# A change to a kernel

A Trainium2 kernel in raw Bass. Each change is traced through the code before it is run; then its result is given, and at the end why.

## The inputs

From the reference program:

~~~python
kernel_name = 'mk_gnn_preln_d4_gnn_r16_1fc772'
~~~

The reference program's inputs, by name, type and shape:

~~~text
x: float32 [6250, 128]
src: int32 [206250]
dst: int32 [206250]
edge_attr_64: float32 [206250, 64]
edge_type_8: int32 [206250]
edge_type_9: int32 [206250]
edge_weight: float32 [206250]
edge_weight1: float32 [206250, 1]
L0_gnn_weight: float32 [8, 128, 128]
L0_gnn_gate_weight: float32 [8, 128, 1]
L1_gnn_We1: float32 [64, 128]
L1_gnn_be1: float32 [128]
L1_gnn_We2: float32 [128, 128]
L1_gnn_be2: float32 [128]
L1_gnn_Wt: float32 [1, 128]
L1_gnn_bt: float32 [128]
L1_gnn_Wn1: float32 [256, 128]
L1_gnn_bn1: float32 [128]
L1_gnn_Wn2: float32 [128, 128]
L1_gnn_bn2: float32 [128]
L2_gnn_W_msg: float32 [128, 128]
L2_gnn_b_msg: float32 [128]
L2_gnn_edge_embed: float32 [9, 128]
L2_gnn_W_ih: float32 [384, 128]
L2_gnn_W_hh: float32 [384, 128]
L2_gnn_b_ih: float32 [384]
L2_gnn_b_hh: float32 [384]
L3_gnn_W1: float32 [128, 128]
L3_gnn_b1: float32 [128]
L3_gnn_W2: float32 [128, 128]
L3_gnn_b2: float32 [128]
L3_gnn_W3: float32 [128, 128]
L3_gnn_b3: float32 [128]
~~~

## The kernel

This version passes the check below. Parts that the changes do not touch are left out, as marked.

~~~python
import concourse.bass as bass
from concourse import mybir
from contextlib import ExitStack
F32 = mybir.dt.float32
I32 = mybir.dt.int32
ALU = mybir.AluOpType
ACT = mybir.ActivationFunctionType
AXX = mybir.AxisListType.X
P = 128
N = 6250
E = 206250
D = 128
NT = -(-N // P)
NP = NT * P
J = 4
CH = J * P
NB = 4
ROUNDS = -(-E // (CH * NB))
NC = ROUNDS * NB
EP = NC * CH
COLS = EP // P
W = 64
ACCW = NP + W
R = 8
NTYPE = 9
TP = 16
EC = 64
EPS = 1e-5
GD = 8
GROUPS = NP // GD
GPR = 8
GROUNDS = GROUPS // GPR
GW = NT * GD
HALF = 256
HALVES = -(-NP // HALF)
GPH = HALF // GD
PLANES = 3
PAIRS = 4
BANKS = 4
PIECES = 7
PT = NT // PIECES
# ... lines 42 to 48 left out
def bass_gnn(nc, A):
    root = ExitStack()
    with root:
# ... lines 52 to 60 left out
        def sbuf(stack, name, shape, dt=F32):
            return stack.enter_context(nc.sbuf_tensor(name, shape, dt))
# ... lines 63 to 82 left out
        dst_rel = sbuf(edge_scope, "dst_rel", [P, COLS])
        src_idx = sbuf(edge_scope, "src_idx", [P, COLS], I32)
        meta = sbuf(edge_scope, "meta", [1, NC, 2], I32)
        iota_w = sbuf(edge_scope, "iota_w", [P, W])
# ... lines 87 to 96 left out
        def norm_vector(dve, s, h, extra_scale=None):
            nc.vector.tensor_reduce(mean[:, :], x[:, :, :], AXX, ALU.add).then_inc(s["summed"], 1)
            dve.wait_ge(s["summed"], 1)
            nc.vector.tensor_scalar(mean[:, :], mean[:, :], 1.0 / D, None, ALU.mult).then_inc(s["mean"], 1)
# ... lines 101 to 109 left out
            nc.vector.tensor_scalar(var[:, :], ssq[:, :], 1.0 / D, EPS, ALU.mult, ALU.add).then_inc(s["var"], 1)
# ... lines 111 to 113 left out
            if extra_scale is not None:
                nc.vector.tensor_tensor(rstd[:, :], rstd[:, :], extra_scale[:, :], ALU.mult).then_inc(s["rstd"], 1)
                dve.wait_ge(s["rstd"], 2)
            for k in range(PIECES):
                dve.wait_ge(s["relu"], k + 1)
                nc.vector.tensor_tensor(h[:, piece(k), :], h[:, piece(k), :],
                                        rstd[:, piece(k)].unsqueeze(2).to_broadcast([P, PT, D]),
                                        ALU.mult).then_inc(s["h"], 1)
# ... lines 122 to 133 left out
        def window_products(rows, onehot, win, counts, onehot_b):
            for j in range(J):
                last = nc.tensor.matmul(win[:, 0:W], rows[:, j, :], onehot[:, j, :],
                                        start=(j == 0), stop=(j == J - 1))
            for j in range(J if counts is not None else 0):
                last = nc.tensor.matmul(win[0:TP, W:2 * W], counts[:, j, :], onehot_b[:, j, :],
                                        start=(j == 0), stop=(j == J - 1))
            return last
        def window_tensor(pe, s, c, rows, onehot, win, counts=None, onehot_b=None):
            pe.wait_ge(s["onehot"], c + 1)
            window_products(rows, onehot, win, counts, onehot_b).then_inc(s["window"], 1)
        def more_windows_tensor(pe, s, q, span, rows, onehot, win, counts=None, onehot_b=None):
            with pe.If(span > W - 1):
                with pe.Fori(0, span >> 6):
                    n = pe.snap(q, min_val=0, max_val=1 << 24)
                    pe.wait_ge(s["x_onehot"], n + 1)
                    window_products(rows, onehot, win, counts, onehot_b).then_inc(s["x_window"], 1)
                    pe.reg_add(q, q, 1)
        def one_hot(c, w, onehot):
            return nc.vector.scalar_tensor_tensor(
                onehot[:, :, :], dst_rel[:, bass.ds(c * J, J)].unsqueeze(2).to_broadcast([P, J, W]),
                neg_w[:, bass.ds(w, 1)], iota_w[:, :].unsqueeze(1).to_broadcast([P, J, W]),
                ALU.add, ALU.is_equal)
        def weigh(c, onehot, weight):
# ... lines 158 to 173 stand in the diff
                                        win[0:TP, W:2 * W], ALU.add)
            return nc.vector.tensor_tensor(acc[:, bass.ds(at, W)], acc[:, bass.ds(at, W)],
                                           win[:, 0:W], ALU.add)
        def close_window(dve, s, q, first, c, least, span, onehot, win, weight=None, onehot_b=None):
            dve.wait_ge(s["added"], c + 1)
            dve.wait_ge(s["window"], c + 1)
            add_window(least, win, onehot_b is not None).then_inc(s["added"], 1)
            with dve.If(span > W - 1):
                dve.reg_mov(first, least)
                with dve.Fori(1, (span >> 6) + 1) as w:
                    n = dve.snap(q, min_val=0, max_val=1 << 24)
                    if onehot_b is not None:
                        one_hot(c, w, onehot_b)
                    made = one_hot(c, w, onehot)
                    made.then_inc(s["x_made"], 1)
                    dve.wait_ge(s["x_made"], n + 1)
                    if weight is not None:
                        weigh(c, onehot, weight).then_inc(s["x_weighed"], 1)
                        dve.wait_ge(s["x_weighed"], n + 1)
                    dve.reg_add(first, first, W)
                    dve.sem_inc(s["x_onehot"], 1)
                    dve.wait_ge(s["x_window"], n + 1)
                    at = dve.snap(first, min_val=0, max_val=NP)
                    add_window(at, win, onehot_b is not None).then_inc(s["x_added"], 1)
# ... lines 198 to 204 stand in the diff
        weights_in = [root.enter_context(nc.semaphore("weights_in"))]
        seen = [112]
        def weights_seen(more_of):
            seen.append(seen[-1] + more_of)
            return seen[-2]
        def gathers():
            passes.append(len(passes) * 16 * J * ROUNDS)
            return passes[-1]
        def round_meta(eng, regs, first_chunk):
            eng.load(regs, meta[0:1, bass.ds(first_chunk, len(regs) // 2), :].rearrange("a c k -> a (c k)"))
            v = [eng.snap(r, min_val=0, max_val=NP - 1) for r in regs]
            return v[0::2], v[1::2]
        def load_flag(eng, s, reg):
            eng.sem_inc(s["begun"], 1)
            eng.load([reg], more[0:1, 0:1])
            return eng.snap(reg, min_val=0, max_val=1)
        with ExitStack() as l0:
            weight0 = sbuf(l0, "weight0", [P, COLS])
            idx8 = sbuf(l0, "idx8", [P, COLS], I32)
            keys = sbuf(l0, "keys", [P, COLS, 2])
            group_at = sbuf(l0, "group_at", [P, GROUPS, 2])
            iota_lo = sbuf(l0, "iota_lo", [P, P], BF16)
            iota_hi = sbuf(l0, "iota_hi", [P, GW], F16)
            record = sbuf(l0, "record", [1, ROUNDS, 3, GPR], I32)
            w0 = sbuf(l0, "w0", [P, R * D])
            g0 = sbuf(l0, "g0", [P, R])
            with ExitStack() as st:
                dst_rows = sbuf(st, "dst_rows", [ROUNDS, NB * J, P], I32)
                rel = sbuf(st, "rel", [P, COLS], I32)
                low_t = sbuf(st, "low_t", [ROUNDS, 2, NB * J])
# ... lines 235 to 248 left out
                dst_cols = sbuf(st, "dst_cols", [P, NC, J], I32)
                both = (square[:, :, :, :].rearrange("p a t d -> p (a t d)")[:, 0:NC * 2].bitcast(I32)
                        .rearrange("p (c k) -> p c k", k=2))
                low = sbuf(st, "low", [ROUNDS, NB, 2], I32)
                high = sbuf(st, "high", [ROUNDS, NB], I32)
                s_rows, s_cols, s_src, s_rel, s_x, s_w = (sem(st, f"in_{n}") for n in
                                                          ("rows", "cols", "src", "rel", "x", "w"))
                s_low, s_high, s_span, s_meta_out, s_meta_in, s_base_in, s_ready, s_id, s_neg = (
                    sem(st, f"setup_{n}") for n in
                    ("low", "high", "span", "meta_out", "meta_in", "base_in", "ready", "id", "neg"))
# ... lines 259 to 264 left out
                def _(sp):
# ... lines 266 to 277 left out
                    sp.dma_start(both, A["meta"].unsqueeze(0).to_broadcast([P, NC, 2])).then_inc(s_base_in, 16)
# ... lines 279 to 283 left out
                    for k, rows in enumerate((tiles_lo, tiles_hi)):
                        sp.dma_start(rows[:, :], A["tiles"][k:k + 1, :].to_broadcast([GP, COLS])).then_inc(s_tile_in, 16)
                    sp.wait_ge(s_gout, 2)
                    sp.dma_start(A["groups"].rearrange("(r a) b -> r a b", a=2), gout[:, :, :]).then_inc(s_g_out, 16)
# ... lines 288 to 293 left out
                def _(act):
# ... lines 295 to 298 left out
                    act.dma_start(weight0[:, :], A["weight_cols"]).then_inc(s_w, 16)
# ... lines 300 to 332 left out
                def _(dve):
# ... lines 334 to 345 left out
                    nc.vector.scalar_tensor_tensor(idx8[:, :], src_idx[:, :], float(R), rel[:, :],
                                                   ALU.mult, ALU.add).then_inc(s_ready, 1)
# ... lines 348 to 356 left out
                    nc.vector.scalar_tensor_tensor(keys[:, :, 0], part_b[:, :], float(P), part_a[:, :],
                                                   ALU.mult, ALU.add).then_inc(s_parts, 1)
# ... lines 359 to 362 left out
                    nc.vector.scalar_tensor_tensor(keys[:, :, 1], part_a[:, :], float(GD), part_b[:, :],
                                                   ALU.mult, ALU.add).then_inc(s_parts, 1)
                    dve.wait_ge(s_tile_in, 32)
                    dve.wait_ge(s_id, 13)
                    for k in range(GB):
# ... lines 368 to 370 left out
                        nc.vector.scalar_tensor_tensor(hit[:, :], tiles_lo[:, :], edge_hi[:, k:k + 1], hit[:, :],
                                                       ALU.is_le, ALU.mult).then_inc(s_hit, 1)
                        dve.wait_ge(s_hit, 5 * k + 2)
                        for to, weight_of in ((glast, up), (gfirst, down)):
                            nc.vector.tensor_tensor(scratch_t[:, :], hit[:, :], weight_of[:, :], ALU.mult).then_inc(s_hit, 1)
                            dve.wait_ge(s_hit, 5 * k + (3 if to is glast else 4))
                            nc.vector.tensor_reduce(to[:, k:k + 1], scratch_t[:, :], AXX, ALU.max).then_inc(s_hits, 1)
                            dve.wait_ge(s_hits, 2 * k + (1 if to is glast else 2))
                        nc.vector.memset(scratch_t[:, 0:1], 0.0).then_inc(s_hit, 1)
                    nc.vector.tensor_scalar(gfirst[:, :], gfirst[:, :], -1.0, float(COLS), ALU.mult, ALU.add).then_inc(s_parts, 1)
# ... lines 381 to 389 left out
            with ExitStack() as st:
# ... lines 391 to 403 left out
                def _(dve):
                    norm_vector(dve, s, h)
                    for t in steps:
# ... lines 407 to 409 left out
                        for k in range(2):
                            last = nc.vector.tensor_tensor(
# ... lines 412 to 414 left out
                        last.then_inc(s_out, 1)
                @block.scalar
                def _(act):
                    norm_scalar(act, s, h)
                    for t in range(NT + 1):
                        if t < NT:
# ... lines 421 to 423 left out
                            nc.scalar.activation(hT[:, t % 2, :], pT[:, t % 2, 0:P], ACT.Copy).then_inc(s_hT, 1)
# ... lines 425 to 456 left out
            def make_pair(key, lo_hot, hi_hot):
                nc.vector.tensor_scalar(lo_hot, iota_lo[:, :], key[:, 0:1], None, ALU.is_equal)
                return nc.vector.tensor_scalar(hi_hot, iota_hi[:, :], key[:, 1:2], None, ALU.is_equal)
            def group_keys(at, size, g, key):
                return nc.vector.tensor_tensor(key, keys[:, bass.ds(at, size), :],
                                               group_at[:, bass.ds(g, 1), :].to_broadcast([P, size, 2]),
                                               ALU.subtract)
            def take_keys(dve, s, g, k, first, key):
                dve.wait_ge(s["made"], g + 1)
                group_keys(first, PAIRS, g, key[:, k % 2, :, :]).then_inc(s["keyed"], 1)
            def group_vector(dve, s, r, t, g, k, first, more_tiles, key, lo_hot, hi_hot):
                half = k % 2
                dve.wait_ge(s["keyed"], g + 1)
                dve.wait_ge(s["taken"], g + 1)
                for j in range(PAIRS):
                    last = make_pair(key[:, half, j, :], lo_hot[:, half * PAIRS + j, :], hi_hot[:, half * PAIRS + j, :])
                last.then_inc(s["made"], 1)
                with dve.If(more_tiles > 0):
                    dve.reg_mov(t, first + PAIRS)
                    with dve.Fori(0, more_tiles):
# ... lines 477 to 484 left out
            def group_tensor(pe, s, r, g, k, more_tiles, bank, lo_hot, hi_hot):
                def product(slot, start, stop):
                    return nc.tensor.matmul(bank, lo_hot[:, slot, :], hi_hot[:, slot, :], start=start, stop=stop)
                half = k % 2
                pe.wait_ge(s["flushed"], g + 1)
                pe.wait_ge(s["made"], g + 3)
                for j in range(PAIRS - 1):
                    product(half * PAIRS + j, j == 0, False)
                with pe.If(more_tiles > 0):
                    with pe.Fori(0, more_tiles):
# ... lines 495 to 497 left out
                        pe.reg_add(r, r, 1)
                product(half * PAIRS + PAIRS - 1, False, True).then_inc(s["taken"], 1)
            def load_record(eng, regs, o, groups=True):
                at = 0 if groups else 2
                eng.load(regs[at * GPR:], record[0:1, bass.ds(o, 1), at:3, :].rearrange("a b c d -> a (b c d)"))
                v = [eng.snap(r, min_val=0, max_val=COLS - PAIRS) for r in regs[:GPR]] if groups else None
                m = [eng.snap(r, min_val=0, max_val=COLS) for r in regs[GPR:2 * GPR]] if groups else None
                c = [eng.snap(r, min_val=0, max_val=NP - 1) for r in regs[2 * GPR:]]
                return v, m, c[0::2], c[1::2]
# ... lines 507 to 513 stand in the diff
                block_out = [h[:, :, :].bitcast(BF16),
                             type_mem[:, 0:NP].bitcast(BF16).rearrange("p (t d) -> p t d", d=HALF)]
                excess = sbuf(st, "excess", [P, 2, GW], BF16)
                limit = sbuf(st, "limit", [P, 1])
                win = psum(st, "e0_win")
                banks = psum(st, "e0_banks", [P, BANKS, BANK])
                s = {n: sem(st, f"e0_{n}") for n in WINDOW_SEMS +
                     ("taken", "made", "keyed", "flushed", "copied", "limit", "y_keyed", "y_made", "y_taken")}
                index_in = [sem(st, f"e0_index{b}") for b in range(NB)]
# ... lines 523 to 527 left out
                def _(sp):
                    def load(b, c):
                        sp.dma_start(staged[:, b, :], idx8[:, bass.ds(c * J, J)]).then_inc(index_in[b], 16)
                    for b in range(NB):
                        load(b, b)
                    with sp.Fori(1, ROUNDS) as o:
                        for b in range(NB):
                            sp.wait_ge(rows_in[b], base + 16 * J * o)
                            load(b, o * NB + b)
                @block.gpsimd
                def _(pool):
                    with pool.Fori(0, ROUNDS) as o:
                        for b in range(NB):
                            pool.wait_ge(index_in[b], 16 * o + 16)
                            pool.wait_ge(s["chunk_done"], o * NB + b + 1)
                            pool.sem_inc(s["begun"], 1)
                            for j in range(J):
                                pool.indirect_dma_start(
                                    rows[:, b, j, :], None, A["table0"],
                                    bass.IndirectOffsetOnAxis(ap=staged[:, b, j:j + 1], axis=0),
                                ).then_inc(rows_in[b], 16)
                @block.tensor
                def _(pe):
                    q = pe.alloc_register("e0_pe_q")
                    r = pe.alloc_register("e0_pe_r")
                    regs = [pe.alloc_register(f"e0_pe_m{k}") for k in range(3 * GPR)]
                    pe.reg_mov(q, 0)
                    pe.reg_mov(r, 0)
                    pe.sem_inc(s["taken"], 2)
                    def one_round(o, groups):
# ... lines 558 to 568 stand in the diff
                        one_round(o, False)
                @block.vector
                def _(dve):
                    q = dve.alloc_register("e0_dve_q")
                    first = dve.alloc_register("e0_dve_first")
                    r = dve.alloc_register("e0_dve_r")
                    t = dve.alloc_register("e0_dve_t")
                    regs = [dve.alloc_register(f"e0_dve_m{k}") for k in range(3 * GPR)]
                    nc.vector.memset(acc[:, :], 0.0).then_inc(s["cleared"], 1)
                    nc.vector.memset(limit[:, :], -256.0).then_inc(s["limit"], 1)
                    dve.wait_ge(s["cleared"], 1)
                    dve.wait_ge(s["limit"], 1)
                    dve.reg_mov(q, 0)
                    dve.reg_mov(r, 0)
# ... lines 583 to 606 stand in the diff
                        bank = banks[:, k % BANKS, 0:GW]
                        nc.scalar.activation(block_out[half][:, :, bass.ds(at, GD)],
                                             bank.rearrange("p (t d) -> p t d", d=GD), ACT.Copy).then_inc(s["copied"], 1)
                        nc.scalar.activation(excess[:, k % 2, :], bank, ACT.Relu, bias=limit[:, 0:1],
                                             accum_out=over[:, bass.ds(g, 1)]).then_inc(s["flushed"], 1)
                    def block_of(h, half, groups, before):
                        if before is not None:
# ... lines 614 to 619 stand in the diff
                        if cols == HALF:
                            act.dma_start(A["counts"][bass.ds(h, 1), :, :].rearrange("a p n -> (a p) n"),
                                          block_out[half].rearrange("p t d -> p (t d)")).then_inc(stored[half], 16)
                        else:
# ... lines 624 to 635 stand in the diff
            with ExitStack() as st:
                lo_hot = sbuf(st, "m_lo_hot", [P, 2 * PAIRS + 1, P], BF16)
                hi_hot = sbuf(st, "m_hi_hot", [P, 2 * PAIRS + 1, GW], BF16)
                key = sbuf(st, "m_key", [P, 3, PAIRS, 2])
                first_digit = sbuf(st, "first_digit", [P, GW], BF16)
                rest = sbuf(st, "rest", [P, GW])
                digits = [h[:, :, :].bitcast(BF16),
                          type_mem[:, 0:NP].bitcast(BF16).rearrange("p (t d) -> p t d", d=HALF)]
                top = sbuf(st, "top", [P, 1])
# ... lines 645 to 647 left out
                s = {n: sem(st, f"m_{n}") for n in
                     ("top", "row", "flag", "taken", "made", "keyed", "flushed", "split_a", "split_b", "split", "stored",
                      "y_keyed", "y_made", "y_taken", "begun")}
# ... lines 651 to 653 left out
                def _(sp):
# ... lines 655 to 657 left out
                    def store(h_at, cols, groups):
                        sp.wait_ge(s["split"], groups)
                        for k in range(2):
                            sp.dma_start(A["counts"][bass.ds(h_at + (k + 1) * HALVES, 1), :, :]
                                         .rearrange("a p (t d) -> (a p) t d", d=HALF)[:, :, 0:cols],
                                         digits[k][:, :, 0:cols]).then_inc(s["stored"], 16)
                    with sp.If(above > 0):
                        sp.sem_inc(s["stored"], 1)
                        with sp.Fori(0, NP // HALF) as b:
                            store(b, HALF, b * GPH + GPH)
                        store(NP // HALF, NP % HALF, GROUPS)
                        sp.wait_ge(s["stored"], HALVES * 32 + 1)
                @block.tensor
                def _(pe):
# ... lines 672 to 678 left out
                    with pe.If(above > 0):
                        pe.reg_mov(r, 0)
                        pe.sem_inc(s["taken"], 2)
                        with pe.Fori(0, GROUNDS) as o:
# ... lines 683 to 687 left out
                def _(dve):
# ... lines 689 to 712 left out
                    with dve.If(above > 0):
                        dve.reg_mov(r, 0)
                        dve.sem_inc(s["made"], 2)
# ... lines 716 to 733 left out
        with ExitStack() as st:
# ... lines 735 to 762 left out
            def _(pe):
                for q in range(QUADS):
                    if q >= 2:
                        pe.wait_ge(s_relu, q - 1)
                    for i, t in enumerate(quad(q)):
                        last = nc.tensor.transpose(pT[:, q % 2, i * P:(i + 1) * P],
                                                   acc[:, t * P:(t + 1) * P], ident[:, :])
                    last.then_inc(s_T, 1)
                pe.wait_ge(s["h"], PIECES)
                pe.wait_ge(s_w, 112)
                for q in range(QUADS + 1):
                    if q < QUADS:
                        if q >= 2:
                            pe.wait_ge(s_hT, q - 1)
                        for i, t in enumerate(quad(q)):
                            last = nc.tensor.transpose(pU[:, q % 2, i * P:(i + 1) * P], h[:, t, :], ident[:, :])
                        last.then_inc(s_U, 1)
                    if q >= 1:
# ... lines 781 to 784 left out
                        for i, t in enumerate(quad(u)):
                            last = nc.tensor.matmul(pO[:, u % 2, i * D:(i + 1) * D],
                                                    hT[:, u % 2, i * P:(i + 1) * P], wn1a[:, :],
                                                    start=True, stop=True)
                        last.then_inc(s_prod, 1)
            @block.scalar
            def _(act):
# ... lines 792 to 800 left out
                for q in range(QUADS):
# ... lines 802 to 805 left out
                    nc.scalar.activation(hT[:, q % 2, 0:n], pU[:, q % 2, 0:n], ACT.Copy).then_inc(s_hT, 1)
# ... lines 807 to 825 left out
        with ExitStack() as st:
            type_f = sbuf(st, "type_f", [P, COLS])
            type_i = sbuf(st, "type_i", [P, COLS], I32)
            rows = sbuf(st, "e1_rows", [P, NB, J, D])
            staged = sbuf(st, "e1_staged", [P, NB, J], I32)
            onehot = sbuf(st, "e1_onehot", [P, 2, J, W])
            onehot_b = sbuf(st, "e1_onehot_b", [P, 2, J, W], BF16)
# ... lines 833 to 840 left out
            win = psum(st, "e1_win")
# ... lines 842 to 844 left out
            s = {n: sem(st, f"e1_{n}") for n in WINDOW_SEMS +
# ... lines 846 to 869 left out
            def _(sp):
                def load(b, c, o):
                    if o is not None:
                        sp.wait_ge(rows_in[b], base + 16 * J * o)
                    sp.dma_start(staged[:, b, :], src_idx[:, bass.ds(c * J, J)]).then_inc(index_in[b], 16)
# ... lines 875 to 885 left out
            def _(pool):
                def gather(b, c, o, first):
# ... lines 888 to 890 left out
                    pool.sem_inc(s["begun"], 1)
# ... lines 892 to 902 left out
            def _(pe):
# ... lines 904 to 909 left out
                def step(c, b, edge):
# ... lines 911 to 927 left out
                    if live(c - 2, edge):
# ... lines 929 to 931 left out
                        for j in range(J):
                            last = nc.tensor.matmul(p3[:, (b - 2) % 2, j * P:(j + 1) * P],
                                                    ef[:, (b - 2) % 2, j * P:(j + 1) * P], wn1b[:, :],
                                                    start=True, stop=True)
                        last.then_inc(s["p3"], 1)
# ... lines 937 to 940 left out
            def _(act):
# ... lines 942 to 946 left out
                def step(c, b, edge):
                    if not edge or c + NB - 1 < NC:
# ... lines 949 to 951 left out
                    if live(c, edge):
# ... lines 953 to 955 left out
                        nc.scalar.activation(tw[:, b % 2, :], time_in[:, b % NB, :], ACT.Sigmoid,
                                             bias=cols1[:, 3:4], scale=cols1[:, 2:3]).then_inc(s["tw"], 1)
# ... lines 958 to 962 left out
                    if live(c - 2, edge):
                        act.wait_ge(s["z"], c - 1)
                        if not edge or c - 2 >= 2:
                            act.wait_ge(s["chunk_done"], c - 3)
# ... lines 967 to 970 left out
                with act.Fori(0, (NC - NB) // SPR - 1) as o:
                    for b in range(SPR):
                        step(o * SPR + NB + b, NB + b, False)
                for c in range(NC - SPR, NC + LAG):
                    step(c, c, True)
            @block.vector
            def _(dve):
                q = dve.alloc_register("e1_dve_q")
                first = dve.alloc_register("e1_dve_first")
                regs = [dve.alloc_register(f"e1_dve_m{k}") for k in range(2 * SPR)]
                nc.vector.memset(acc[:, :], 0.0).then_inc(s["cleared"], 1)
                nc.vector.memset(typeT[:, :], 0.0).then_inc(s["cleared"], 1)
                dve.wait_ge(s["type_in"], 16)
                nc.vector.tensor_scalar(type_f[:, :], type_i[:, :], 0.0, float(NTYPE - 1),
                                        ALU.max, ALU.min).then_inc(s["cleared"], 1)
                dve.wait_ge(s["cleared"], 3)
                dve.reg_mov(q, 0)
                dve.sem_inc(s["added"], 1)
                dve.reg_mov(q, 0)
                m = []
                def load_meta(first_chunk):
                    m[:] = round_meta(dve, regs, first_chunk)
                def step(c, b, edge):
                    if live(c - 2, edge):
                        k = (b - 2) % 2
                        nc.vector.tensor_tensor(
# ... lines 997 to 1003 stand in the diff
                        if not edge or c - 1 >= 2:
                            dve.wait_ge(s["p3"], c - 2)
                        k = (b - 1) % 2
                        nc.vector.scalar_tensor_tensor(ef[:, k, :], p2[:, k, :], cols1[:, 1:2], tw[:, k, :],
                                                       ALU.add, ALU.mult).then_inc(s["ef"], 1)
                    if live(c - 3, edge):
                        least, span = (v[summed(c, b, edge)] for v in m)
                        k = (b - 3) % 2
                        close_window(dve, s, q, first, c - 3, least, span, onehot[:, k, :, :], win,
                                     onehot_b=onehot_b[:, k, :, :])
                    if live(c - 2, edge):
# ... lines 1015 to 1017 left out
                        dve.wait_ge(rows_in[slot], base + (c - 2 - slot) * (16 * J // NB) + 16 * J)
                        if not edge or c - 2 >= 2:
                            dve.wait_ge(s["msg"], c - 3)
                        nc.vector.tensor_tensor(z[:, k, :], p3[:, k, :],
                                                rows[:, (b - 2) % NB, :, :].rearrange("p j d -> p (j d)"),
                                                ALU.add).then_inc(s["z"], 1)
                run_steps(dve, step, load_meta)
        with ExitStack() as st:
# ... lines 1026 to 1032 left out
            def _(pe):
# ... lines 1034 to 1036 left out
                for q in range(QUADS):
                    if q >= 2:
                        pe.wait_ge(s_x, q - 1)
                    for i, t in enumerate(quad(q)):
                        to = pO[:, q % 2, i * D:(i + 1) * D]
                        nc.tensor.matmul(to, acc[:, t * P:(t + 1) * P], wn2[:, :], start=True, stop=False)
                        last = nc.tensor.matmul(to, typeT[:, t * P:(t + 1) * P], bn2_row[:, :], start=False, stop=True)
                    last.then_inc(s_O, 1)
# ... lines 1045 to 1067 left out
        def split_scalar(act, s, parts, source, at, size, count, gap):
            dst = [parts[k][:, bass.ds(at, size), :] for k in range(3)]
            nc.scalar.activation(dst[0], source, ACT.Copy).then_inc(s["part"], 1)
            act.wait_ge(s["rest"], 2 * count + 1)
            nc.scalar.activation(dst[1], gap, ACT.Copy).then_inc(s["part"], 1)
            act.wait_ge(s["rest"], 2 * count + 2)
            nc.scalar.activation(dst[2], gap, ACT.Copy).then_inc(s["part"], 1)
        def split_vector(dve, s, parts, source, at, size, count, gap):
            dve.wait_ge(s["part"], 3 * count + 1)
            nc.vector.tensor_tensor(gap, source, parts[0][:, bass.ds(at, size), :], ALU.subtract).then_inc(s["rest"], 1)
            dve.wait_ge(s["part"], 3 * count + 2)
            nc.vector.tensor_tensor(gap, gap, parts[1][:, bass.ds(at, size), :], ALU.subtract).then_inc(s["rest"], 1)
# ... lines 1080 to 1136 left out
        def product(pe, s, above, loaded, ring, digit_ring, parts, sums, c, k, tiles, self_loops):
            width = tiles * P
            def tile_products(block, i, t, start=False, stop=False):
# ... lines 1140 to 1143 left out
                for part in range(3):
                    last = nc.tensor.matmul(to, parts[part][:, bass.ds(t, 1), :], counts,
# ... lines 1146 to 1148 left out
            for j in range(PIECES):
                pe.wait_ge(loaded[j], c * 16 + 16)
                if j == PIECES - 1:
                    with pe.If(above > 0):
                        with pe.Fori(1, PLANES) as plane:
                            with pe.Fori(0, PIECES) as m:
                                n = (c * (PLANES - 1) + plane - 1) * PIECES + m
                                pe.wait_ge(s["d_loaded"], n * 16 + 16)
                                for i in range(PT):
                                    last = tile_products(digit_ring, i, m * PT + i)
                                last.then_inc(s["d_used"], 1)
                for i in range(PT):
                    t = j * PT + i
                    last = tile_products(ring[:, j, :, :, :], i, t, t == 0, t == NT - 1)
                last.then_inc(s["used"], 1)
# ... lines 1164 to 1168 left out
        with ExitStack() as l2:
            parts = [sbuf(l2, f"parts2{k}", [P, NT, D], BF16)[:, :, :] for k in range(3)]
            split_all("split2", parts)
            with ExitStack() as st:
# ... lines 1173 to 1214 left out
                def _(pe):
                    above = product_setup(pe, s)
                    pe.wait_ge(weights_in[0], 112)
                    def step(c, k, tiles, before):
# ... lines 1219 to 1230 left out
                        for i in range(before):
                            last = nc.tensor.transpose(pT[:, i * P:(i + 1) * P],
                                                       held[:, (k + 1) % 2, i, :], ident[:, :])
                        last.then_inc(s["MT"], 1)
                        pe.wait_ge(s["mh"], u + 1)
                        for i in range(before):
# ... lines 1237 to 1246 left out
                            last = nc.tensor.matmul(to, ones[0:1, :], bhh[:, G1], start=False, stop=True)
                        last.then_inc(s["gates"], 1)
# ... lines 1249 to 1251 left out
                def _(act):
                    act.sem_inc(s["out"], 2)
                    def step(c, k, tiles, before):
                        if before:
# ... lines 1256 to 1259 left out
                            nc.scalar.activation(hT[:, 0:width], pT[:, 0:width], ACT.Copy).then_inc(s["mh"], 1)
                            act.wait_ge(s["gates"], u + 1)
                            for i in range(0, before, 2):
                                n = min(2, before - i)
                                last = nc.scalar.activation(rz[:, i:i + n, :],
                                                            pR[:, i // 2, 0:n * 2 * D].rearrange("p (i g) -> p i g", i=n),
                                                            ACT.Sigmoid)
                            last.then_inc(s["rz"], 1)
# ... lines 1268 to 1270 left out
                        if tiles:
                            act.wait_ge(s["used"], c * PIECES + 2 * PIECES)
                            nc.scalar.activation(agg[:, k, 0:tiles * P], sums[:, k, 0:tiles * P],
                                                 ACT.Copy).then_inc(s["out"], 1)
                    run_chunks(step)(act)
                @block.vector
                def _(dve):
                    dve.wait_ge(weights_in[0], 112)
                    nc.vector.tensor_tensor(bih[:, G2], bih[:, G2], bhh[:, G2], ALU.add).then_inc(s["bias"], 1)
                    def step(c, k, tiles, before):
                        if before:
                            gru(c - 1, before)
                        if tiles:
                            nc.vector.tensor_copy(held[:, k, 0:tiles, :],
                                                  h[:, bass.ds(c * 4, tiles), :]).then_inc(s["held"], 1)
                    def gru(u, before):
                        dve.wait_ge(s["rz"], u + 1)
                        b = slice(0, before)
                        for i in range(0, before, 2):
                            n = min(2, before - i)
                            pair = pN[:, i // 2, 0:n * 2 * D].rearrange("p (i g) -> p i g", i=n)
                            last = nc.vector.tensor_tensor(pre[:, i:i + n, :], rz[:, i:i + n, 0:D], pair[:, :, D:2 * D], ALU.mult)
                        last.then_inc(s["v"], 1)
                        dve.wait_ge(s["v"], u * 4 + 1)
                        for i in range(0, before, 2):
                            n = min(2, before - i)
                            pair = pN[:, i // 2, 0:n * 2 * D].rearrange("p (i g) -> p i g", i=n)
                            last = nc.vector.tensor_tensor(pre[:, i:i + n, :], pre[:, i:i + n, :], pair[:, :, 0:D], ALU.add)
                        last.then_inc(s["pre"], 1)
# ... lines 1300 to 1304 left out
                        nc.vector.tensor_tensor(pre[:, b, :], pre[:, b, :], rz[:, b, D:2 * D], ALU.mult).then_inc(s["v"], 1)
# ... lines 1306 to 1324 left out
        for conv in range(3):
            last_conv = conv == 2
            with ExitStack() as st:
# ... lines 1328 to 1360 left out
                def _(pe):
                    above = product_setup(pe, s)
                    pe.wait_ge(weights_in[0], w_base + 32)
                    def step(c, k, tiles, before):
                        if tiles:
                            product(pe, s, above, loaded, ring, digit_ring, now, sums, c, k, tiles, True)
                        if before:
                            pe.wait_ge(s["out"], c + 2)
                            for i in range(before):
                                last = nc.tensor.matmul(pO[:, i * P:(i + 1) * P],
                                                        agg[:, (k + 1) % 2, i * P:(i + 1) * P], w[:, :],
                                                        start=True, stop=True)
                            last.then_inc(s["O"], 1)
                    run_chunks(step)(pe)
                @block.scalar
                def _(act):
                    act.sem_inc(s["out"], 2)
                    def step(c, k, tiles, before):
                        if before:
                            u = c - 1
                            act.wait_ge(s["y"], u + 1)
                            if not last_conv:
                                for i in range(before):
                                    last = nc.scalar.activation(y[:, i, :], y[:, i, :], ACT.Relu,
                                                                scale=dinv[:, bass.ds(u * 4 + i, 1)])
                                last.then_inc(s["h"], 1)
# ... lines 1387 to 1389 left out
                        if tiles:
                            act.wait_ge(s["used"], c * PIECES + 2 * PIECES)
                            nc.scalar.activation(agg[:, k, 0:tiles * P], sums[:, k, 0:tiles * P],
                                                 ACT.Copy).then_inc(s["out"], 1)
                    run_chunks(step)(act)
                @block.vector
                def _(dve):
                    dve.wait_ge(weights_in[0], w_base + 32)
                    def step(c, k, tiles, before):
# ... lines 1399 to 1402 left out
                        for i in range(before):
                            last = nc.vector.scalar_tensor_tensor(y[:, i, :], pO[:, i * P:(i + 1) * P],
                                                                  dinv[:, bass.ds(u * 4 + i, 1)], bias[:, :],
                                                                  ALU.mult, ALU.add)
                        last.then_inc(s["y"], 1)
# ... lines 1408 to 1465 left out
~~~

## The check

Each version is built for the chip and then run in the instruction-level simulator with its race detector on. The run must end, and the outputs must be finite and agree with the reference within bounds. A version can fail by a data race, a semaphore race, a deadlock, NaN or inf, wrong values, a read of memory that it has not written, or a refusal by the build. The simulator fills memory that was never written with NaN and refuses most reads of bytes that still belong to an earlier tile.

## Change 1, to the kernel above

~~~diff
--- before.py
+++ after.py
@@ -158,16 +158,10 @@
             return nc.vector.tensor_tensor(onehot[:, :, :], onehot[:, :, :],
                                            weight[:, bass.ds(c * J, J)].unsqueeze(2)
                                            .to_broadcast([P, J, W]), ALU.mult)
-        def open_window(dve, s, c, onehot, weight=None, onehot_b=None):
+        def open_window(s, c, onehot, onehot_b=None, made_sem="onehot"):
             if onehot_b is not None:
                 one_hot(c, 0, onehot_b)
-            if weight is None:
-                made = one_hot(c, 0, onehot)
-            else:
-                for j in range(J):
-                    made = nc.vector.tensor_scalar(onehot[:, j, :], iota_w[:, :], dst_rel[:, bass.ds(c * J + j, 1)],
-                                                   weight[:, bass.ds(c * J + j, 1)], ALU.is_equal, ALU.mult)
-            made.then_inc(s["onehot"], 1)
+            one_hot(c, 0, onehot).then_inc(s[made_sem], 1)
         def add_window(at, win, counts):
             if counts:
                 nc.vector.tensor_tensor(typeT[:, bass.ds(at, W)], typeT[:, bass.ds(at, W)],
@@ -198,7 +192,7 @@
                     dve.wait_ge(s["x_added"], n + 1)
                     dve.reg_add(q, q, 1)
             dve.sem_inc(s["chunk_done"], 1)
-        WINDOW_SEMS = ("onehot", "added", "window", "cleared", "chunk_done", "begun",
+        WINDOW_SEMS = ("onehot", "added", "window", "compared", "cleared", "chunk_done", "begun",
                        "x_onehot", "x_window", "x_made", "x_weighed", "x_added")
         rows_in = [root.enter_context(nc.semaphore(f"rows_in{b}")) for b in range(NB)]
         passes = []
@@ -507,7 +501,7 @@
             with ExitStack() as st:
                 rows = sbuf(st, "e0_rows", [P, NB, J, D])
                 staged = sbuf(st, "e0_staged", [P, NB, J], I32)
-                onehot = sbuf(st, "e0_onehot", [P, J, W])
+                onehot = sbuf(st, "e0_onehot", [P, 2, J, W])
                 lo_hot = sbuf(st, "lo_hot", [P, 2 * PAIRS + 1, P], BF16)
                 hi_hot = sbuf(st, "hi_hot", [P, 2 * PAIRS + 1, GW], BF16)
                 key = sbuf(st, "key", [P, 3, PAIRS, 2])
@@ -558,11 +552,11 @@
                         _, more_tiles, _, span = load_record(pe, regs, o, groups)
                         for b in range(NB):
                             pe.wait_ge(rows_in[b], base + 16 * J * o + 16 * J)
-                            window_tensor(pe, s, o * NB + b, rows[:, b, :, :], onehot, win)
+                            window_tensor(pe, s, o * NB + b, rows[:, b, :, :], onehot[:, b % 2, :, :], win)
                             for k in range(2 * b, 2 * b + 2) if groups else ():
                                 group_tensor(pe, s, r, o * GPR + k, k, more_tiles[k], banks[:, k % BANKS, 0:GW],
                                              lo_hot, hi_hot)
-                            more_windows_tensor(pe, s, q, span[b], rows[:, b, :, :], onehot, win)
+                            more_windows_tensor(pe, s, q, span[b], rows[:, b, :, :], onehot[:, b % 2, :, :], win)
                     with pe.Fori(0, GROUNDS) as o:
                         one_round(o, True)
                     with pe.Fori(GROUNDS, ROUNDS) as o:
@@ -583,24 +577,34 @@
                     dve.sem_inc(s["added"], 1)
                     dve.sem_inc(s["made"], 2)
                     dve.sem_inc(s["chunk_done"], NB)
-                    def one_round(o, groups):
+                    def one_round(o, groups, last=False):
                         gfirst, more_tiles, least, span = load_record(dve, regs, o, groups)
                         for b in range(NB):
                             for k in range(2 * b, 2 * b + 2) if groups else ():
                                 take_keys(dve, s, o * GPR + k, k, gfirst[k], key)
-                            open_window(dve, s, o * NB + b, onehot, weight0)
+                            if not (last and b == NB - 1):
+                                open_window(s, o * NB + b + 1, onehot[:, (b + 1) % 2, :, :], made_sem="compared")
                             for k in range(2 * b, 2 * b + 2) if groups else ():
                                 group_vector(dve, s, r, t, o * GPR + k, k, gfirst[k], more_tiles[k],
                                              key, lo_hot, hi_hot)
-                            close_window(dve, s, q, first, o * NB + b, least[b], span[b], onehot, win, weight0)
+                            close_window(dve, s, q, first, o * NB + b, least[b], span[b],
+                                         onehot[:, b % 2, :, :], win, weight0)
+                    open_window(s, 0, onehot[:, 0, :, :], made_sem="compared")
                     with dve.Fori(0, GROUNDS) as o:
                         one_round(o, True)
-                    with dve.Fori(GROUNDS, ROUNDS) as o:
+                    with dve.Fori(GROUNDS, ROUNDS - 1) as o:
                         one_round(o, False)
+                    one_round(ROUNDS - 1, False, last=True)
                 @block.scalar
                 def _(act):
                     act.sem_inc(s["flushed"], BANKS)
                     act.wait_ge(s["limit"], 1)
+                    def weigh_chunk(c, half):
+                        act.wait_ge(s["compared"], c + 1)
+                        for j in range(J):
+                            last = nc.scalar.activation(onehot[:, half, j, :], onehot[:, half, j, :], ACT.Copy,
+                                                        scale=weight0[:, bass.ds(c * J + j, 1)])
+                        last.then_inc(s["onehot"], 1)
                     def flush(g, k, half, at):
                         act.wait_ge(s["flushed"], g + BANKS - 1)
                         act.wait_ge(s["taken"], g + 3)
@@ -614,6 +618,8 @@
                             act.wait_ge(stored[half], before)
                         with act.Fori(0, groups // GPR) as i:
                             for k in range(GPR):
+                                if k % 2 == 0:
+                                    weigh_chunk(h * (GPH // 2) + i * NB + k // 2 + 1, (k // 2 + 1) % 2)
                                 flush(h * GPH + i * GPR + k, k, half, i * (GPR * GD) + k * GD)
                         act.wait_ge(s["copied"], h * GPH + groups)
                         cols = groups * GD
@@ -624,12 +630,15 @@
                             act.dma_start(A["counts"][h, :, :].rearrange("p (t d) -> p t d", d=HALF)[:, :, 0:cols],
                                           block_out[half][:, :, 0:cols]).then_inc(stored[half], 16)
                     whole = NP // HALF
+                    weigh_chunk(0, 0)
                     block_of(0, 0, GPH, None)
                     block_of(1, 1, GPH, None)
                     with act.Fori(1, whole // 2) as i:
                         for half in range(2):
                             block_of(2 * i + half, half, GPH, 16 * i)
                     block_of(whole, 0, GROUPS - whole * GPH, 16 * (whole // 2))
+                    for c in range(GROUPS // 2 + 1, NC):
+                        weigh_chunk(c, c % 2)
                     act.wait_ge(stored[0], 16 * (whole // 2 + 1))
                     act.wait_ge(stored[1], 16 * (whole // 2))
                     act.wait_ge(s["flushed"], GROUPS + BANKS)
@@ -997,7 +1006,7 @@
                             oh_type[:, k, :, :], iota_w[:, 0:TP].unsqueeze(1).to_broadcast([P, J, TP]),
                             type_f[:, bass.ds((c - 2) * J, J)].unsqueeze(2).to_broadcast([P, J, TP]),
                             ALU.is_equal).then_inc(s["types"], 1)
-                        open_window(dve, s, c - 2, onehot[:, k, :, :], onehot_b=onehot_b[:, k, :, :])
+                        open_window(s, c - 2, onehot[:, k, :, :], onehot_b[:, k, :, :])
                     if live(c - 1, edge):
                         dve.wait_ge(s["p2"], c)
                         dve.wait_ge(s["tw"], c)
~~~

### Trace

1. The hunks in order.
 - `open_window`: drops `dve` and `weight`, gains `made_sem`; it now writes only an unweighted `one_hot`.
 - `WINDOW_SEMS`: gains `"compared"`.
 - `e0_onehot`: grows from [P, J, W] to [P, 2, J, W].
 - PE `one_round`: `window_tensor` and `more_windows_tensor` read `onehot[:, b % 2, :, :]`; `win` stays single.
 - DVE: compares chunk c+1 before closing chunk c, with a prologue for chunk 0. The last round is peeled.
 - ACT: new `weigh_chunk` scales `onehot` in place by `weight0` and increments `onehot`. It is called before even-k flushes, once up front, and in a tail loop.
 - e1: the call to `open_window` is adapted.

2. Sizes. ROUNDS = ceil(206250/2048) = 101 and NC = 404. NT = 49, NP = 6272, GROUPS = 784, GROUNDS = 98, GPH = 32, `whole` = 24. `e0_onehot` grows by 4·64·4 = 1024 bytes per partition. The total cannot be formed, because earlier allocations are left out, and the growth is small.

3. Does ACT weigh every chunk once?
 - The prologue does chunk 0.
 - Block h, trip i, even k does chunk h·16 + i·4 + k//2 + 1. Block 0 gives 1..16, and block 23 gives 369..384.
 - Block 24 has 16 groups, so i is 0..1, giving 385..392. The tail is `range(393, 404)`.
 - Together that is 0..403 in order. The half `(k // 2 + 1) % 2` matches the chunk's parity, since h·16 + i·4 is even.
 The ACT side is complete.

4. Does DVE produce every `compared`? The prologue gives 1 for chunk 0. Round o, slot b does chunk 4o+b+1 into half (b+1)%2; for b=3 that is chunk 4o+4, half 0. The loops cover rounds 0..97 and 98..99, then the peeled round 100 does chunks 401, 402, 403 and skips 404. The total is 404, so `act.wait_ge(s["compared"], c + 1)` can be met up to c = 403.

5. Do the operands of the new activation hold? `onehot[:, half, j, :]` is fp32 SBUF, in place. The scale is `weight0[:, bass.ds(c * J + j, 1)]`, a [P,1] pointer, which the Trainium skill's page "ScalarE: Activation LUTs" allows. Copy computes scale·in, so it gives the equality times the weight, the same value as before. `weight0` comes from an earlier block under the same name.

6. Can DVE overwrite a half that is still in use? Take c = 5. DVE writes chunk 6 into half 0, last used by chunk 4. `close_window` for chunk 4 waited for `dve.wait_ge(s["window"], c + 1)`, i.e. 5, which PE's last matmul of chunk 4 increments. PE had waited for ACT's `onehot` ≥ 5. Extra windows of chunk 4 end with `dve.wait_ge(s["x_window"], n + 1)`. The compare of chunk 6 is behind all of these in DVE's stream, so this write is ordered. ACT meanwhile touches only the half just compared, after `compared`.

7. Can the three engines deadlock? For chunk 5, groups 10 and 11:
 - ACT weighs chunk 6 before `flush(10)`, needing `compared` ≥ 7. DVE issues that before `group_vector(10)`.
 - DVE reaches that compare after closing chunk 4, which needs PE's window 4 and any extra windows.
 - PE reaches those extra windows after groups 8 and 9. They need `flushed` ≥ 9 and 10; with the initial BANKS = 4, that is the flushes of groups through 4 and 5. ACT makes those before it weighs chunk 4 or while doing earlier work.
 - `group_vector(10)` needs `taken` ≥ 11, initial 2, so group 8.
 No cycle appears. In the tail, weighing waits only on `compared`.

8. What protects `win`? PE's `window_tensor` is printed whole: `pe.wait_ge(s["onehot"], c + 1)` and then `window_products(...)`, whose first matmul writes `win[:, 0:W]` with `start=True`. There is one `win = psum(st, "e0_win")`, and the index passed does not alternate. The reader is DVE's `add_window`: `tensor_tensor(acc..., acc..., win[:, 0:W], ALU.add)`.
 In the old order, DVE issued the add of chunk c first and then made `onehot` for c+1. PE's wait on `onehot` therefore stood behind the read of `win`. Does the new order keep that?

9. Run chunk 5 and chunk 6 without extra windows.
 - DVE: compare chunk 6, `compared` = 7; `group_vector` 10 and 11; then `close_window` for chunk 5, which waits for `window` ≥ 6 and reads `win`.
 - ACT: `weigh_chunk(6, 0)` waits for `compared` ≥ 7 only, then `onehot` = 7.
 - PE: products of chunk 5, `window` = 6; groups 10 and 11; then `rows_in[2]` for chunk 6 and `onehot` ≥ 7; then matmuls into `win`.
 Nothing on PE's path includes DVE's add of chunk 5.

10. Could another wait supply the edge?
 - `group_tensor(11)` waits for `made` ≥ 14. With the initial 2 that is `made` of group 11, which DVE issues before `close_window` of chunk 5, so too early.
 - `flushed` comes from ACT, whose flush waits on `taken`, a PE semaphore, and on `flushed` itself. None follows DVE's add.
 - `rows_in[2]` for chunk 6: the pool waits for `chunk_done` ≥ 7 with NB = 4 preset, so only chunks 0..2 must be done.
 - `added` is waited on only by DVE in the printed e0 code, and PE's e0 round body is printed in full.
 - Extra windows do order the first add through `x_onehot`, but the last extra add itself is again followed by no wait on PE. With span ≤ 63 even that edge is absent.

11. How exposed is it in the tail? Rounds 98..100 have no groups. DVE has compared chunk 393 before closing 392, ACT can weigh it, and PE goes from the products of 392 straight to those of 393 once its rows are there. The DVE add of 392 becomes ready at the very increment that frees PE. The Trainium skill's PSUM page says a TensorE write and a VectorE access to one bank and quadrant at once is `PSUM_COLLISION`, and asks for a semaphore guard by bank. Here both touch the same columns too, so it is a plain write after read with no edge.

12. e1's call: `open_window(s, c - 2, onehot..., onehot_b...)` keeps the default `made_sem="onehot"` and both compares, as the old no-weight path did. Nothing changes there. PE's e1 step is left out and is not needed.

13. Weighing. Counts, halves, operands and progress all close. The fault is the single `win`: moving the signal for chunk c+1 ahead of the add of chunk c removes the only edge that kept PE from overwriting `win`. The missing edge exists from chunk 1 on, on every schedule, so the race detector should meet it early. Wrong sums would be only a consequence. The forecast is a data race on `e0_win`.

Verdict before the run: it fails with a data race (chance of passing: 5 in 100).

### Result

The version failed with a data race.

~~~text
PsumBankConflict: PSUM bank conflict (core 0): PE WRITE(e0_win) and the earlier DVE READ(e0_win) both use PSUM bank 0, partitions 0-31, and nothing orders them: the earlier instruction is DVE instruction #220 and engine PE is only synchronized with DVE instructions through #219.
Prior Instruction I-2268 : DVE TensorTensor out=[dt.float32@acc_set:R[DVE_tmp_2271][[6336, 128], [1, 64]]] in=[dt.float32@acc_set:R[DVE_tmp_2271][[6336, 128], [1, 64]], dt.float32@e0_win_set:[[512, 128], [1, 64]]] op=AluOpType.add  update:S[e0_added]++1
Current Instruction I-1654 :  PE Matmult wait:S[e0_onehot]>=R[PE_tmp_1651] out=[dt.float32@e0_win_set:[[512, 128], [1, 64]]] in=[dt.float32@e0_onehot_set+256:[[512, 128], [1, 64]], dt.float32@e0_rows_set+512:[[2048, 128], [1, 128]]] start_tensor_calc=True stop_tensor_calc=False tile_size=(128, 128) tile_position=(0, 0) 
~~~

## Trying a fix

Steps 8 to 10 found this fault: DVE instruction #220 is the `add_window` read of `e0_win`, PE's matmul waits only on `e0_onehot`, and that reaches #219. Alternating two `win` banks makes the compare two chunks later, already behind the add, supply the edge.

~~~diff
--- before.py
+++ after.py
@@ -510,5 +510,5 @@
                 excess = sbuf(st, "excess", [P, 2, GW], BF16)
                 limit = sbuf(st, "limit", [P, 1])
-                win = psum(st, "e0_win")
+                win = psum(st, "e0_win", [P, 2, BANK])
                 banks = psum(st, "e0_banks", [P, BANKS, BANK])
                 s = {n: sem(st, f"e0_{n}") for n in WINDOW_SEMS +
@@ -553,9 +553,11 @@
                         for b in range(NB):
                             pe.wait_ge(rows_in[b], base + 16 * J * o + 16 * J)
-                            window_tensor(pe, s, o * NB + b, rows[:, b, :, :], onehot[:, b % 2, :, :], win)
+                            window_tensor(pe, s, o * NB + b, rows[:, b, :, :], onehot[:, b % 2, :, :],
+                                          win[:, b % 2, :])
                             for k in range(2 * b, 2 * b + 2) if groups else ():
                                 group_tensor(pe, s, r, o * GPR + k, k, more_tiles[k], banks[:, k % BANKS, 0:GW],
                                              lo_hot, hi_hot)
-                            more_windows_tensor(pe, s, q, span[b], rows[:, b, :, :], onehot[:, b % 2, :, :], win)
+                            more_windows_tensor(pe, s, q, span[b], rows[:, b, :, :], onehot[:, b % 2, :, :],
+                                                win[:, b % 2, :])
                     with pe.Fori(0, GROUNDS) as o:
                         one_round(o, True)
@@ -589,5 +591,5 @@
                                              key, lo_hot, hi_hot)
                             close_window(dve, s, q, first, o * NB + b, least[b], span[b],
-                                         onehot[:, b % 2, :, :], win, weight0)
+                                         onehot[:, b % 2, :, :], win[:, b % 2, :], weight0)
                     open_window(s, 0, onehot[:, 0, :, :], made_sem="compared")
                     with dve.Fori(0, GROUNDS) as o:
~~~

Chunk c+2 reuses the bank of chunk c, and its `compared` increment follows every add of chunk c on DVE, extra windows included. NB is even, so the parity holds across rounds. The new cost is one PSUM bank: two for `win` and four for `banks` make six of eight, and the message puts `e0_win` at bank 0. Left-out allocations and a hidden second fault are the remaining risks. No wait is added, so no new cycle arises. Chance of passing: 88 in 100.

The patched version passed the check.

One statement above the patch needs correcting: by the code, the `onehot` count that PE waits for reaches only the compare of the next chunk, which DVE issues before `group_vector`. It is the wait on `made` in `group_tensor` that can carry PE on to the DVE instruction just before the add.

The run confirms that alternating the two banks keeps the accesses the check flagged in different banks and that the wider `win` fits in PSUM; the patched version was not run on a chip. The patch cures the fault and keeps the early compare and ACT's weighing. It gives up one more PSUM bank and adds no wait. The hunk for the extra windows was not tested alone.

## Why change 1 failed

The Trainium skill's PSUM page gives the rule: accesses of two engines to one bank and quadrant must be semaphore-guarded, and guarding by bank is the simple form. Before the change, DVE made the one-hot of chunk c+1 only after `add_window` of chunk c, so `pe.wait_ge(s["onehot"], c + 1)` kept PE behind the read of `win`. A chip would be harmed if the accesses overlap (a collision error and wrong data) or if PE's write comes before the read (an overwritten product); neither was run.

The trace in hindsight. The forecast before the run was right. Step 8 decided it, by asking what still orders the single `win`; steps 9 and 10 followed chunk 6 and found no replacement edge. The counts recompute: 404 chunks, weighing blocks ending at 392, `made` 14 for group 11, `chunk_done` 7 covering chunks 0 to 2. The failing run shows that the ordinary add is unprotected; it does not show the same for the last extra-window add, which the two banks of the patched version also cover. Step 5's origin of `weight0` and step 2's space rested partly on left-out lines; the patched version passed with both as they stood.

To carry over. When a producer's signal for the next chunk is moved ahead of the consumer's work on the current one, check whether that signal was also the only edge guarding a tile that stays single-buffered, here one in PSUM; doubling the SBUF operand does not double `win`.
